# A change to a kernel

A Trainium2 kernel in raw Bass. Each change is traced through the code before it is run; then its result is given, and at the end why.

## The inputs

From the reference program:

~~~python
kernel_name = 'mk_adaln_d2_jaxref_r8_0394e6'
~~~

The reference program's inputs, by name, type and shape:

~~~text
L0_attn_inputs_q: float32 [8, 512, 128]
L0_attn_wq: float32 [128, 128]
L0_attn_bq: float32 [128]
L0_attn_aq: float32 [1]
L0_attn_wk: float32 [128, 128]
L0_attn_bk: float32 [128]
L0_attn_ak: float32 [1]
L0_attn_wv: float32 [128, 128]
L0_attn_bv: float32 [128]
L0_attn_av: float32 [1]
L0_attn_wo: float32 [128, 128]
L0_attn_bo: float32 [128]
L0_ffn_gate_w: float32 [8, 128]
L0_ffn_gate_b: float32 [8]
L0_ffn_rms_w: float32 [8]
L0_ffn_w1: float32 [8, 128, 256]
L0_ffn_b1: float32 [8, 256]
L0_ffn_w2: float32 [8, 256, 128]
L0_ffn_b2: float32 [8, 128]
L0_c: float32 [8, 128]
L0_wmod: float32 [128, 768]
L1_attn_W_q: float32 [128, 128]
L1_attn_W_k: float32 [128, 128]
L1_attn_W_v: float32 [128, 128]
L1_attn_W_o: float32 [128, 128]
L1_attn_W_down_kv: float32 [128, 32]
L1_attn_W_up_k: float32 [32, 128]
L1_attn_W_up_v: float32 [32, 128]
L1_ffn_W1: float32 [512, 128]
L1_ffn_b1: float32 [512]
L1_ffn_W2: float32 [128, 512]
L1_ffn_b2: float32 [128]
L1_ffn_scale: float32 []
L1_c: float32 [8, 128]
L1_wmod: float32 [128, 768]
~~~

## The kernel

This version passes the check below.

~~~python
import math
from itertools import zip_longest
from contextlib import ExitStack
import numpy as np
import concourse.bass as bass
from concourse import mybir
F32 = mybir.dt.float32
BF16 = mybir.dt.bfloat16
U32 = mybir.dt.uint32
ALU = mybir.AluOpType
ACT = mybir.ActivationFunctionType
AX_X = mybir.AxisListType.X
B, S, D = 8, 512, 128
H, DH = 16, 8
P = 128
NT = S // P
GH = 4
NG = H // GH
GROUPS = B * NG
HEADS = B * H
SPLITS = 3
KROWS = SPLITS * SPLITS * DH
VC = DH + 1
EX, HID = 8, 256
EU = EX * HID // P
MH = 512
MU = MH // P
LN_EPS = 1e-5
ATT_EPS = 1e-5
RMS_EPS = float(np.finfo(np.float32).eps)
NORM_EPS = 1e-6
YAT_BASE = math.sqrt(D) / math.log(1 + D)
DOT_SCALE = 1 / math.sqrt(D)
ZERO_GUARD = 1e-12
SA, CA, GA, SB, CB, GB = range(6)
LAYER = {"B": 0, "D": 1}
LAG = {"B": 3, "D": 2}
UNROLL = 8
OUT_LAG = 6
FILL = 2
PAIR = 2
TURNS = B // PAIR
class Order:
    def __init__(self, eng, sem, base):
        self.eng, self.sem, self.base, self.n = eng, sem, base, 0
    def __call__(self, ins):
        self.n += 1
        ins.then_inc(self.sem, 1)
        self.eng.wait_ge(self.sem, self.base + self.n)
OWN = {"dveA": 34, "dveC": 38, "dveE": 16, "actA": 2, "actC": 3, "actE": 1}
def own_base(eng, ph, i):
    before = sum(OWN[eng + q] * TURNS for q in "ACE"[:"ACE".index(ph)])
    return i * OWN[eng + ph] + before
SCORES0 = 2 * GH * 2 - 7
TURNED0 = 13
QUOT0 = 3
PV0 = 2
DOWN0 = 4
STACK = 2 * SPLITS * SPLITS * 16
class At:
    def __init__(self, turn, L):
        self.place = turn * 2
        self.turn = turn + LAYER[L] * (HEADS // UNROLL)
        self.group, self.head = self.turn * 2, self.turn * UNROLL
def build(nc, xT, cT, wmod, wqkv, bqkv, alpha, wo0, bo0, gwT, gb, rms, w1, b1, w2, b2,
          l1w, l1down, l1up, l1wo, mw1, mb1, mw2, mb2, scale, ident_in, blk_in, decay_in,
          parts, x1, out):
    ctx = ExitStack()
    with ctx:
        def sb(name, shape, dt=F32):
            return ctx.enter_context(nc.sbuf_tensor(name, shape, dt))
        sems = {}
        def sem(name):
            if name not in sems:
                sems[name] = ctx.enter_context(nc.semaphore(name))
            return sems[name]
        vall = sb("vall", [P, GROUPS, NT, GH, VC])
        vg = sb("vg", [P, 2, NT, GH, 32])
        oall = sb("oall", [P, GROUPS, NT, GH * DH])
        qst = sb("qst", [P, 2, GH, S], BF16)
        kst = sb("kst", [P, 2, GH, S], BF16)
        decay = sb("decay", [P, NT, S])
        big = sb("big", [P, 56 * S])
        small = sb("small", [P, 64])
        mod = sb("mod", [P, B, 12])
        mbs = sb("mbs", [P, PAIR, 12])
        ident = sb("ident", [P, P])
        mean_w = sb("mean_w", [P, P])
        ones = sb("ones", [P, P])
        blk = sb("blk", [P, P])
        wmod_sb = big[:, 46 * S:49 * S].rearrange("p (l m) -> p l m", l=2)
        c_sb = sb("c_sb", [P, 2, B])
        sil = sb("sil", [P, 4, 2, B])
        w_qkv = sb("w_qkv", [P, 3, D])
        b_qkv = sb("b_qkv", [P, 3])
        al = sb("al", [P, 3])
        s_base = sb("s_base", [P, 3])
        s_yat = sb("s_yat", [P, 3])
        wn = sb("wn", [P, 3])
        wo0_sb = sb("wo0_sb", [P, D])
        bo0_sb = sb("bo0_sb", [P, 1])
        gw_sb = sb("gw_sb", [P, EX])
        gb_sb = sb("gb_sb", [P, EX])
        rms_sb = sb("rms_sb", [P, EX])
        w1_sb = big[:, 46 * S:50 * S].rearrange("p (u c) -> p u c", u=EU)
        b1_sb = sb("b1_sb", [P, EU])
        w2_sb = big[:, 50 * S:54 * S].rearrange("p (u c) -> p u c", u=EU)
        b2_sb = sb("b2_sb", [P, EX])
        b2s = sb("b2s", [P, 1])
        l1w_sb = sb("l1w_sb", [P, 3, D])
        dn_sb = sb("dn_sb", [P, 32])
        up_sb = sb("up_sb", [32, 2, D])
        wo1_sb = sb("wo1_sb", [P, D])
        mw1_sb = sb("mw1_sb", [P, MH])
        mb1_sb = sb("mb1_sb", [P, MU])
        mw2_sb = sb("mw2_sb", [P, MU, D])
        mb2_sb = sb("mb2_sb", [P, 1])
        sc_sb = sb("sc_sb", [P, 1])
        ps = ctx.enter_context(nc.psum_tensor("ps", [P, 8, 512], F32))
        HS = NT * S
        Y = [big[:, n * HS:(n + 1) * HS] for n in range(4)]
        A = [big[:, (4 + n) * HS:(5 + n) * HS] for n in range(2)]
        PT = [big[:, (6 + 4 * n) * HS:(10 + 4 * n) * HS].rearrange("p (j t s) -> p j t s", j=GH, t=NT)
              for n in range(2)]
        class Work:
            def __init__(self, p):
                self.p = p
                self.mb = mbs[:, p, :]
                self.ev = evs[:, p]
                self.tiny = tinies[:, p, :]
                def at(*slots):
                    for n in slots:
                        yield big[:, (23 * p + n) * S:(23 * p + n + 1) * S]
                self.xb, self.xc, self.sq, self.v, self.r, self.t, self.h = at(0, 1, 2, 3, 4, 5, 6)
                self.rest, self.y = at(14, 14)
                self.q, self.k, self.vv, self.den, self.qq, self.kk, self.c, self.nv = at(7, 8, 9, 13, 15, 16, 17, 18)
                self.d = list(at(10, 11, 12))
                self.os, self.oT, self.ao, self.kv, self.lat, self.ngb = at(10, 11, 12, 10, 11, 15)
                self.g = list(at(7, 8, 9, 13))
                self.w1e, self.w2e, self.evm, self.ev2, self.res = at(15, 16, 17, 18, 12)
                pair = lambda n: big[:, (23 * p + n) * S:(23 * p + n) * S + SPLITS * S // 2].bitcast(BF16)\
                    .rearrange("p (a s) -> p a s", a=SPLITS)
                self.pq, self.pk = pair(19), pair(21)
            def bank(self, n):
                return ps[:, 4 * self.p + n, :]
            def sem(self, ph, name):
                return sem(f"{ph}{self.p}_{name}")
        tinies = sb("tinies", [P, PAIR, 32])
        evs = sb("evs", [32, PAIR, 2, P])
        work = [Work(p) for p in range(PAIR)]
        pvs = sb("pvs", [P, 2, S])
        mx = sb("mx", [P, 4, NT])
        nb = sb("nb", [P, 4, NT])
        rec = sb("rec", [P, 2, NT * GH])
        def bank(n):
            return ps[:, n, :]
        block = ctx.enter_context(nc.Block())
        def wait_apart(eng, s, value):
            if not isinstance(value, int):
                value = eng.to_reg(value)
            eng.wait_ge(sem("loaded"), LOADED)
            eng.wait_ge(s, value)
        def in_turns(*steps):
            for _ in zip_longest(*steps):
                pass
        def norm_mean(w):
            nc.tensor.matmul(w.bank(0), mean_w[:, :], w.xb, start=True, stop=True)\
              .then_inc(w.sem("N", "mean"), 1)
        def norm_var(pe, w, n):
            pe.wait_ge(w.sem("N", "sq"), n + 1)
            nc.tensor.matmul(w.bank(1), mean_w[:, :], w.sq, start=True, stop=True)\
              .then_inc(w.sem("N", "var"), 1)
        def norm_pe(pe, w, n):
            pe.wait_ge(w.sem("N", "x"), n + (1 - TURNS))
            norm_mean(w)
            yield
            norm_var(pe, w, n)
            yield
        def norm_act(act, own, w, n):
            act.wait_ge(w.sem("N", "xc"), n + 1)
            nc.scalar.activation(w.sq, w.xc, ACT.Square).then_inc(w.sem("N", "sq"), 1)
            yield
            act.wait_ge(w.sem("N", "v"), n + 1)
            own(nc.scalar.activation(w.r, w.v, ACT.Ln))
            nc.scalar.activation(w.r, w.r, ACT.Exp, scale=-0.5).then_inc(w.sem("N", "r"), 1)
            yield
        def newton(own, v, r, t):
            own(nc.vector.tensor_tensor(t, r, r, ALU.mult))
            own(nc.vector.tensor_tensor(t, t, v, ALU.mult))
            own(nc.vector.tensor_scalar(t, t, -0.5, 1.5, ALU.mult, ALU.add))
            own(nc.vector.tensor_tensor(r, r, t, ALU.mult))
        def norm_dve(dve, own, w, n, shift, gain):
            dve.wait_ge(w.sem("N", "mean"), n + 1)
            nc.vector.tensor_tensor(w.xc, w.xb, w.bank(0), ALU.subtract).then_inc(w.sem("N", "xc"), 1)
            yield
            dve.wait_ge(w.sem("N", "var"), n + 1)
            nc.vector.tensor_scalar(w.v, w.bank(1), LN_EPS, None, ALU.add).then_inc(w.sem("N", "v"), 1)
            yield
            dve.wait_ge(w.sem("N", "r"), n + 1)
            newton(own, w.v, w.r, w.t)
            own(nc.vector.tensor_tensor(w.h, w.xc, w.r, ALU.mult))
            nc.vector.tensor_scalar(w.h, w.h, w.mb[:, gain:gain + 1], w.mb[:, shift:shift + 1],
                                    ALU.mult, ALU.add).then_inc(w.sem("N", "h"), 1)
            yield
        def split(own, w, src, dst, done):
            own(nc.vector.tensor_copy(dst[:, 0, :], src))
            own(nc.vector.tensor_tensor(w.rest, src, dst[:, 0, :], ALU.subtract))
            own(nc.vector.tensor_copy(dst[:, 1, :], w.rest))
            own(nc.vector.tensor_tensor(w.rest, w.rest, dst[:, 1, :], ALU.subtract))
            nc.vector.tensor_copy(dst[:, 2, :], w.rest).then_inc(done, 1)
        def store_parts(sp, ph, layer, w, i, o):
            sp.wait_ge(w.sem(ph, ("pq", "pk")[o]), i + 1 + o)
            for a in range(SPLITS):
                dst = parts[layer, o, bass.ds(i * PAIR + w.p, 1), :, a, :, :].rearrange("o h d t -> (o h) d t")
                sp.dma_start(dst, (w.pq, w.pk)[o][:, a, :]).then_inc(w.sem(ph, "stored"), 16)
        def parts_stored(eng, ph):
            for w in work:
                eng.wait_ge(w.sem(ph, "stored"), 16 + TURNS * 2 * SPLITS * 16)
        def load_x(sp, ph, src, w, i, done):
            wait_apart(sp, done, i + 1)
            sp.dma_start(w.xb, src[:, bass.ts(i * PAIR + w.p, S)]).then_inc(w.sem("N", "load"), 16)
        def values_to_groups(own, w, i, n):
            by = w.bank(n).rearrange("p (t g j d) -> p g t j d", t=NT, g=NG, j=GH)
            for g in range(NG):
                own(nc.vector.tensor_copy(vall[:, bass.ds(i * (PAIR * NG) + (w.p * NG + g), 1), :, :, 0:DH]
                                          .rearrange("p o t j d -> p (o t) j d"), by[:, g]))
        def batch_in_pool(pool, ph, w, i, done, with_out):
            wait_apart(pool, done, i + 1)
            nc.gpsimd.tensor_copy(w.mb, mod[:, bass.ds(i * PAIR + w.p, 1), :].rearrange("p o m -> p (o m)"))\
              .then_inc(w.sem("N", "mb"), 1)
            if with_out:
                for g in range(NG):
                    nc.gpsimd.tensor_copy(
                        w.os.rearrange("p (t g c) -> p t g c", t=NT, g=NG)[:, :, g, :],
                        oall[:, bass.ds(i * (PAIR * NG) + (w.p * NG + g), 1), :, :].rearrange("p o t c -> p (o t) c"))\
                      .then_inc(w.sem(ph, "os"), 1)
        def attn_out_pe(pe, ph, w, i, n, wo):
            pe.wait_ge(w.sem(ph, "os"), i * NG + NG)
            for t in range(NT):
                last = nc.tensor.transpose(w.bank(0)[:, t * P:(t + 1) * P], w.os[:, t * P:(t + 1) * P],
                                           ident[:, :])
            last.then_inc(w.sem("O", "oT"), 1)
            yield
            pe.wait_ge(w.sem("O", "oTs"), n + 1)
            nc.tensor.matmul(w.bank(1), wo[:, :], w.oT, start=True, stop=True)\
              .then_inc(w.sem("O", "ao"), 1)
            yield
        def attn_out_dve(dve, own, ph, w, i, n, bias, gate):
            dve.wait_ge(w.sem("O", "oT"), n + 1)
            nc.vector.tensor_copy(w.oT, w.bank(0)).then_inc(w.sem("O", "oTs"), 1)
            yield
            dve.wait_ge(w.sem("N", "mb"), i + (TURNS * "ACE".index(ph) + 1))
            dve.wait_ge(w.sem("N", "load"), i * 16 + (TURNS * "ACE".index(ph) + 1) * 16)
            dve.wait_ge(w.sem("O", "ao"), n + 1)
            own(nc.vector.tensor_scalar(w.ao, w.bank(1), bias, w.mb[:, gate:gate + 1], ALU.add, ALU.mult))
            nc.vector.tensor_tensor(w.xb, w.xb, w.ao, ALU.add).then_inc(w.sem("N", "x"), 1)
            yield
        def mlp_pe(pe, ph, w, i, n, up, down):
            def rise(u):
                if u >= 2:
                    pe.wait_ge(w.sem(ph, "gelu"), i * n + (u - 1))
                nc.tensor.matmul(w.bank(u % 2), up(u), w.h, start=True, stop=True)\
                  .then_inc(w.sem(ph, "up"), 1)
            rise(0)
            rise(1)
            yield
            for u in range(n):
                if u + 2 < n:
                    rise(u + 2)
                pe.wait_ge(w.sem(ph, "gelu"), i * n + (u + 1))
                nc.tensor.matmul(w.bank(2), down(u), w.g[u % 4], start=(u == 0), stop=(u == n - 1))\
                  .then_inc(w.sem(ph, "down"), 1)
                yield
        def mlp_act(act, ph, w, i, n, bias):
            for u in range(n):
                act.wait_ge(w.sem(ph, "down"), i * n + (u + 1))
                act.wait_ge(w.sem(ph, "up"), i * n + (u + 1))
                nc.scalar.activation(w.g[u % 4], w.bank(u % 2), ACT.Gelu, bias=bias[:, u:u + 1])\
                  .then_inc(w.sem(ph, "gelu"), 1)
                yield
        def each_slot(eng, L, slot):
            for turn in range(FILL):
                for s in range(UNROLL):
                    slot(s, At(turn, L), lambda n, turn=turn: turn * UNROLL + n >= 0)
            with eng.Fori(FILL, HEADS // UNROLL) as i:
                at = At(i, L)
                for s in range(UNROLL):
                    slot(s, at, lambda n: True)
            end = At(HEADS // UNROLL, L)
            for s in range(LAG[L] + OUT_LAG):
                slot(s, end, lambda n: n < 0)
        def attn_sp(sp, L):
            src_of = [parts[LAYER[L], o].rearrange("b (g j) a d t -> (b g) j a d t", g=NG) for o in range(2)]
            with sp.Fori(0, GROUPS // 2) as i:
                for g in range(2):
                    sp.wait_ge(sem("scores"), At(i, L).head * 2 + (8 * g + 1))
                    for a in range(SPLITS):
                        for r in range(SPLITS):
                            row = (a * SPLITS + r) * DH
                            for o, st, part in ((0, qst, r), (1, kst, a)):
                                src = src_of[o][bass.ds(i * 2 + g, 1), :, part, :, :]
                                sp.dma_start(st[row:row + DH, g, :, :], src.rearrange("o j d t -> d (o j) t"))\
                                  .then_inc(sem(f"stack{g}"), 16)
        def attn_pool(pool, L):
            with pool.Fori(0, GROUPS // 2) as i:
                for g in range(2):
                    wait_apart(pool, sem("pv"), At(i, L).group + (g + 1))
                    nc.gpsimd.tensor_copy(
                        vg[:, g, :, :, 0:VC],
                        vall[:, bass.ds(i * 2 + g, 1), :, :, :].rearrange("p o t j c -> p (o t) j c"))\
                      .then_inc(sem("vg"), 1)
        def attn_pe(pe, L, wait_read):
            def scores(n, at):
                par = (n // GH) % 2
                if n % GH == 0:
                    pe.wait_ge(sem(f"stack{par}"), at.turn * STACK + STACK)
                for c in range(2):
                    wait_read(n, c, at)
                    for t in (2 * c, 2 * c + 1):
                        last = nc.tensor.matmul(bank(t), qst[:, par, n % GH, t * P:(t + 1) * P],
                                                kst[:, par, n % GH, :], start=True, stop=True)
                    last.then_inc(sem("scores"), 1)
            def transposes(n, at):
                pe.wait_ge(sem("probs"), at.head + (n + 1))
                for kt in range(NT):
                    pe.wait_ge(sem(f"evac{kt % 2}"), at.head * 2 + (2 * n + kt // 2 + 1))
                    for t in range(NT):
                        last = nc.tensor.transpose(ps[:, 4 + kt % 2, t * P:(t + 1) * P],
                                                   Y[n % 4][:, t * S + kt * P:t * S + (kt + 1) * P], ident[:, :])
                    last.then_inc(sem("turned"), 1)
            def values(n, kt, at):
                g, par = n // GH, (n // GH) % 2
                if kt == 0:
                    for k in range(2):
                        pe.wait_ge(sem(f"evac{k}"), at.head * 2 + (8 * g + 9))
                    pe.wait_ge(sem("vg"), at.group + (g + 1))
                    pe.wait_ge(sem("pvs"), at.group + (g + 1))
                for j in range(GH):
                    last = nc.tensor.matmul(ps[32 * j:32 * j + 32, 6, :], vg[:, par, kt, j, :], PT[par][:, j, kt, :],
                                            start=(kt == 0), stop=(kt == NT - 1))
                if kt == NT - 1:
                    last.then_inc(sem("pv"), 1)
            def by_token(n, at):
                g, par = n // GH, (n // GH) % 2
                pe.wait_ge(sem("pvs"), at.group + (g + 2))
                pe.wait_ge(sem("out"), at.group + (g + 1))
                for t in range(NT):
                    last = nc.tensor.transpose(ps[:, 7, t * P:(t + 1) * P], pvs[:, par, t * P:(t + 1) * P],
                                               ident[:, :])
                last.then_inc(sem("pvT"), 1)
            def slot(s, at, on):
                if on(s):
                    scores(s, at)
                n = s - LAG[L]
                if on(n):
                    transposes(n, at)
                if n % GH == 0 and on(n - 2 * GH):
                    by_token(n - 2 * GH, at)
                if on(n - GH):
                    values(n - GH, n % GH, at)
            each_slot(pe, L, slot)
        def group_out_dve(dve, L, n, at, on):
            m = n - n % GH - 2 * GH
            g, par = m // GH, (m // GH) % 2
            if n % GH == 0 and on(m):
                dve.wait_ge(sem("pv"), at.group + (g + 1 + PV0))
                nc.vector.tensor_copy(pvs[:, par, :], bank(6)).then_inc(sem("pvs"), 1)
            if n % GH == 1 and on(m):
                dve.wait_ge(sem("pvT"), at.group + (g + 1))
                by = bank(7).rearrange("p (m c) -> p m c", c=32)
                nc.vector.reciprocal(rec[:, par, :], by[:, :, DH]).then_inc(sem("rec"), 1)
                dve.wait_ge(sem("rec"), at.group + (g + 1))
                dst = oall[:, bass.ds(at.place + g, 1), :, :].rearrange("p o t (j d) -> p (o t j) d", d=DH)
                nc.vector.tensor_tensor(dst, by[:, :, 0:DH],
                                        rec[:, par, :].unsqueeze(2).broadcast_to([P, NT * GH, DH]), ALU.mult)\
                  .then_inc(sem("out"), 1)
        def attn1_act(act):
            def slot(s, at, on):
                if on(s):
                    act.wait_ge(sem("turned"), at.head * 4 + (4 * s + 1))
                    for c in range(2):
                        act.wait_ge(sem("scores"), at.head * 2 + (2 * s + c + 1 + SCORES0))
                        nc.scalar.activation(Y[s % 4][:, c * 2 * S:(c + 1) * 2 * S],
                                             ps[:, 2 * c:2 * c + 2, :].rearrange("p a s -> p (a s)"),
                                             ACT.Square).then_inc(sem("scored"), 1)
                n = s - 1
                if on(n):
                    act.wait_ge(sem("abs"), at.head + (n + 1))
                    nc.scalar.activation(A[n % 2], A[n % 2], ACT.Ln).then_inc(sem("ln"), 1)
                    act.wait_ge(sem("ln"), at.head + (n + 1))
                    nc.scalar.activation(A[n % 2], A[n % 2], ACT.Exp, scale=-2.0).then_inc(sem("inv"), 1)
                n = s - 2
                if on(n):
                    act.wait_ge(sem("bias"), at.head + (n + 1))
                    for t in range(NT):
                        sl = Y[n % 4][:, t * S:(t + 1) * S]
                        last = nc.scalar.activation(sl, sl, ACT.Exp, bias=nb[:, n % 4, t:t + 1], scale=0.5)
                    last.then_inc(sem("probs"), 1)
            each_slot(act, "B", slot)
        def attn1_dve(dve):
            def evac(n, kt, at):
                dve.wait_ge(sem("turned"), at.head * 4 + (4 * n + kt + 1 + TURNED0))
                nc.vector.tensor_copy(PT[(n // GH) % 2][:, n % GH, kt, :], bank(4 + kt % 2))\
                  .then_inc(sem(f"evac{kt % 2}"), 1)
            def slot(s, at, on):
                if on(s):
                    dve.wait_ge(sem("scored"), at.head * 2 + (2 * s + 4))
                    nc.vector.tensor_scalar(Y[s % 4], Y[s % 4], 1.0, ZERO_GUARD, ALU.subtract, ALU.subtract)\
                      .then_inc(sem("den"), 1)
                    dve.wait_ge(sem("den"), at.head + (s + 1))
                    nc.vector.tensor_scalar(A[s % 2].bitcast(U32), Y[s % 4].bitcast(U32), 0x7fffffff, None,
                                            ALU.bitwise_and).then_inc(sem("abs"), 1)
                n, m = s - 1, s - 3
                group_out_dve(dve, "B", m, at, on)
                if on(m):
                    evac(m, 0, at)
                    evac(m, 1, at)
                for t in range(NT):
                    if on(n):
                        if t == 0:
                            wait_apart(dve, sem("inv"), at.head + (n + 1))
                        sl = slice(t * S, (t + 1) * S)
                        nc.vector.tensor_tensor_reduce(out=Y[n % 4][:, sl], in0=Y[n % 4][:, sl], in1=A[n % 2][:, sl],
                                                       scale=-1.0, scalar=-3e38, op0=ALU.mult, op1=ALU.max,
                                                       accum_out=mx[:, n % 4, t:t + 1]).then_inc(sem("quot"), 1)
                    if on(m) and t in (1, 2):
                        evac(m, t + 1, at)
                if on(n):
                    dve.wait_ge(sem("quot"), at.head * 4 + (4 * n + 4 + QUOT0))
                    nc.vector.tensor_scalar(nb[:, n % 4, :], mx[:, n % 4, :], -0.5, None, ALU.mult)\
                      .then_inc(sem("bias"), 1)
            each_slot(dve, "B", slot)
        def attn2_act(act):
            def slot(s, at, on):
                for t in range(NT):
                    n = s - 1
                    if on(n):
                        if t == 0:
                            act.wait_ge(sem("bias"), at.head + (n + 1))
                        sl = Y[n % 4][:, t * S:(t + 1) * S]
                        ins = nc.scalar.activation(sl, sl, ACT.Exp, bias=nb[:, n % 4, t:t + 1], scale=DOT_SCALE)
                        if t == NT - 1:
                            ins.then_inc(sem("probs"), 1)
                    n = s - 2
                    if on(n) and t % 2:
                        act.wait_ge(sem("turned"), at.head * 4 + (4 * n + t + 1 + TURNED0))
                        nc.scalar.activation(PT[(n // GH) % 2][:, n % GH, t, :], bank(5), ACT.Copy)\
                          .then_inc(sem("evac1"), 1)
            each_slot(act, "D", slot)
        def attn2_dve(dve):
            def slot(s, at, on):
                for t in range(NT):
                    if on(s):
                        if t == 0:
                            dve.wait_ge(sem("turned"), at.head * 4 + (4 * s + 1))
                        wait_apart(dve, sem("scores"), at.head * 2 + (2 * s + t // 2 + 1 + SCORES0))
                        nc.vector.tensor_tensor_reduce(out=Y[s % 4][:, t * S:(t + 1) * S], in0=bank(t),
                                                       in1=decay[:, t, :],
                                                       scale=1.0, scalar=-3e38, op0=ALU.mult, op1=ALU.max,
                                                       accum_out=mx[:, s % 4, t:t + 1]).then_inc(sem("quot"), 1)
                    n = s - 2
                    if on(n) and t % 2 == 0:
                        dve.wait_ge(sem("turned"), at.head * 4 + (4 * n + t + 1 + TURNED0))
                        nc.vector.tensor_copy(PT[(n // GH) % 2][:, n % GH, t, :], bank(4)).then_inc(sem("evac0"), 1)
                if on(s):
                    dve.wait_ge(sem("quot"), at.head * 4 + (4 * s + 4 + QUOT0))
                    nc.vector.tensor_scalar(nb[:, s % 4, :], mx[:, s % 4, :], -DOT_SCALE, None, ALU.mult)\
                      .then_inc(sem("bias"), 1)
                group_out_dve(dve, "D", s - 2, at, on)
            each_slot(dve, "D", slot)
        loads = [(c_sb[:, :, :], cT), (wmod_sb[:, :, :], wmod), (mean_w[:, :], blk_in[:, 0, :]),
                 (ident[:, :], ident_in), (blk[:, :], blk_in[:, 1, :]), (ones[:, :], blk_in[:, 2, :]),
                 (w_qkv[:, :, :], wqkv), (b_qkv[:, :], bqkv), (al[:, :], alpha.partition_broadcast(P)),
                 (decay[:, :, :], decay_in), (wo0_sb[:, :], wo0), (bo0_sb[:, :], bo0), (gw_sb[:, :], gwT),
                 (gb_sb[:, :], gb.partition_broadcast(P)), (rms_sb[:, :], rms.partition_broadcast(P)),
                 (b1_sb[:, :], b1), (b2_sb[:, :], b2),
                 (l1w_sb[:, :, :], l1w), (dn_sb[:, :], l1down), (up_sb[:, :, :], l1up), (wo1_sb[:, :], l1wo),
                 (mw1_sb[:, :], mw1), (mb1_sb[:, :], mb1), (mw2_sb[:, :, :], mw2), (mb2_sb[:, :], mb2),
                 (sc_sb[:, :], scale.partition_broadcast(P))]
        LOADED = 16 * len(loads)
        @block.sync
        def _(sp):
            for dst, src in loads:
                sp.dma_start(dst, src).then_inc(sem("loaded"), 16)
            sp.wait_ge(sem("modps"), 1)
            with sp.Fori(0, TURNS) as i:
                for w in work:
                    load_x(sp, "A", xT, w, i, w.sem("A", "pk"))
                for o in range(2):
                    for w in work:
                        store_parts(sp, "A", 0, w, i, o)
            parts_stored(sp, "A")
            sp.wait_ge(sem("zeros"), 4)
            attn_sp(sp, "B")
            sp.wait_ge(sem("out"), GROUPS + 1)
            sp.dma_start(w1_sb, w1).then_inc(sem("experts"), 16)
            sp.dma_start(w2_sb, w2).then_inc(sem("experts"), 16)
            with sp.Fori(0, TURNS) as i:
                for w in work:
                    wait_apart(sp, w.sem("C", "xst"), i * 16 + 16)
                    load_x(sp, "C", xT, w, i, w.sem("C", "pk"))
                for w in work:
                    sp.wait_ge(w.sem("N", "x"), i * 2 + 2)
                    sp.dma_start(x1[:, bass.ts(i * PAIR + w.p, S)], w.xb).then_inc(w.sem("C", "xst"), 16)
                for o in range(2):
                    for w in work:
                        store_parts(sp, "C", 1, w, i, o)
            parts_stored(sp, "C")
            for w in work:
                sp.wait_ge(w.sem("C", "xst"), 16 + 16 * TURNS)
            attn_sp(sp, "D")
            sp.wait_ge(sem("out"), 2 * GROUPS + 1)
            with sp.Fori(0, TURNS) as i:
                for w in work:
                    load_x(sp, "E", x1, w, i, w.sem("E", "res"))
                for w in work:
                    sp.wait_ge(w.sem("E", "res"), i + 2)
                    sp.dma_start(out[:, bass.ts(i * PAIR + w.p, S)], w.res).then_inc(w.sem("E", "outd"), 16)
            for w in work:
                sp.wait_ge(w.sem("E", "outd"), 16 + 16 * TURNS)
        @block.gpsimd
        def _(pool):
            first = [("scored", 2), ("quot", QUOT0), ("turned", TURNED0), ("scores", SCORES0), ("pv", PV0),
                     ("pvs", 1), ("out", 1), ("evac0", 1), ("evac1", 1)]
            for p in range(PAIR):
                first += [(f"A{p}_pk", 1), (f"C{p}_pk", 1), (f"E{p}_res", 1), (f"A{p}_stored", 16),
                          (f"C{p}_stored", 16), (f"C{p}_xst", 16), (f"E{p}_outd", 16),
                          (f"C{p}_down", DOWN0), (f"E{p}_down", DOWN0)]
            for n, (name, count) in enumerate(first):
                nc.gpsimd.memset(small[:, n:n + 1], 0.0).then_inc(sem(name), count)
            nc.gpsimd.memset(s_base[:, :], YAT_BASE).then_inc(sem("base"), 1)
            nc.gpsimd.memset(vg[:, :, :, :, :], 0.0).then_inc(sem("zeros"), 1)
            nc.gpsimd.memset(vall[:, :, :, :, DH:VC], 1.0).then_inc(sem("zeros"), 1)
            pool.wait_ge(sem("loaded"), LOADED)
            pool.wait_ge(sem("base"), 1)
            nc.gpsimd.tensor_tensor(s_yat[:, :], s_base[:, :], al[:, :], ALU.pow).then_inc(sem("yat"), 1)
            pool.wait_ge(sem("mod"), 1)
            with pool.Fori(0, TURNS) as i:
                for w in work:
                    batch_in_pool(pool, "A", w, i, w.sem("A", "pk"), False)
            for w in work:
                pool.wait_ge(w.sem("A", "pk"), TURNS + 1)
            pool.wait_ge(sem("zeros"), 4)
            attn_pool(pool, "B")
            pool.wait_ge(sem("out"), GROUPS + 1)
            with pool.Fori(0, TURNS) as i:
                for w in work:
                    batch_in_pool(pool, "C", w, i, w.sem("C", "pk"), True)
            for w in work:
                pool.wait_ge(w.sem("C", "pk"), TURNS + 1)
            attn_pool(pool, "D")
            pool.wait_ge(sem("out"), 2 * GROUPS + 1)
            with pool.Fori(0, TURNS) as i:
                for w in work:
                    batch_in_pool(pool, "E", w, i, w.sem("E", "res"), True)
        def first_guess(act, own, ready, v, r, done, i):
            act.wait_ge(ready, i + 1)
            own(nc.scalar.activation(r, v, ACT.Ln))
            nc.scalar.activation(r, r, ACT.Exp, scale=-0.5).then_inc(done, 1)
        def a_act(act, w, i):
            own = Order(act, w.sem("N", "act"), own_base("act", "A", i))
            yield from norm_act(act, own, w, i)
            act.wait_ge(w.sem("N", "h"), i + 1)
            nc.scalar.activation(w.sq, w.h, ACT.Square).then_inc(w.sem("A", "h2"), 1)
            act.wait_ge(w.sem("A", "dot"), i + 1)
            for j in range(3):
                nc.scalar.activation(w.d[j], w.bank(1 + j), ACT.Square).then_inc(w.sem("A", "d2"), 1)
            yield
            act.wait_ge(w.sem("A", "qkv"), i * 3 + 1)
            nc.scalar.activation(w.qq, w.q, ACT.Square).then_inc(w.sem("A", "qq"), 1)
            act.wait_ge(w.sem("A", "qkv"), i * 3 + 2)
            nc.scalar.activation(w.kk, w.k, ACT.Square).then_inc(w.sem("A", "qq"), 1)
            yield
            first_guess(act, own, w.sem("A", "nv"), w.nv, w.c, w.sem("A", "c"), i)
            assert own.n == OWN["actA"]
        def c_act(act, w, i):
            own = Order(act, w.sem("N", "act"), own_base("act", "C", i))
            yield from norm_act(act, own, w, i * 2 + TURNS)
            first_guess(act, own, w.sem("C", "ms"), w.tiny[:, 0:4], w.tiny[:, 4:8], w.sem("C", "rms"), i)
            yield
            act.wait_ge(w.sem("C", "lm"), i + 1)
            nc.scalar.activation(w.t[:, 32:64], w.t[:, 0:32], ACT.Exp, scale=2.0).then_inc(w.sem("C", "le"), 1)
            yield
            yield from mlp_act(act, "C", w, i, EU, b1_sb)
            yield from norm_act(act, own, w, i * 2 + (TURNS + 1))
            assert own.n == OWN["actC"]
        def e_act(act, w, i):
            own = Order(act, w.sem("N", "act"), own_base("act", "E", i))
            yield from norm_act(act, own, w, i + 3 * TURNS)
            yield from mlp_act(act, "E", w, i, MU, mb1_sb)
            assert own.n == OWN["actE"]
        @block.scalar
        def _(act):
            act.wait_ge(sem("loaded"), LOADED)
            nc.scalar.preload_act_table_set("natural_log_exp_and_others")
            nc.scalar.activation(sil[:, 0], c_sb[:, :, :], ACT.Exp, scale=-1.0).then_inc(sem("sil_e"), 1)
            with act.Fori(0, TURNS) as i:
                in_turns(*(a_act(act, w, i) for w in work))
            attn1_act(act)
            with act.Fori(0, TURNS) as i:
                nc.scalar.preload_act_table_set("natural_log_exp_and_others")
                in_turns(*(c_act(act, w, i) for w in work))
            nc.scalar.preload_act_table_set("natural_log_exp_and_others")
            attn2_act(act)
            with act.Fori(0, TURNS) as i:
                nc.scalar.preload_act_table_set("natural_log_exp_and_others")
                in_turns(*(e_act(act, w, i) for w in work))
        def a_pe(pe, w, i):
            pe.wait_ge(w.sem("N", "load"), i * 16 + 16)
            norm_mean(w)
            yield
            norm_var(pe, w, i)
            yield
            pe.wait_ge(w.sem("N", "h"), i + 1)
            for j in range(3):
                last = nc.tensor.matmul(w.bank(1 + j), w_qkv[:, j, :], w.h, start=True, stop=True)
            last.then_inc(w.sem("A", "dot"), 1)
            pe.wait_ge(w.sem("A", "h2"), i + 1)
            nc.tensor.matmul(w.bank(0), ones[:, :], w.sq, start=True, stop=True).then_inc(w.sem("A", "n2"), 1)
            yield
            pe.wait_ge(w.sem("A", "s2"), i + 1)
            nc.tensor.matmul(w.bank(0), blk[:, :], w.qq, start=True, stop=True).then_inc(w.sem("A", "nn"), 1)
            pe.wait_ge(w.sem("A", "qkv"), i * 3 + 3)
            for t in range(NT):
                last = nc.tensor.transpose(w.bank(1)[:, t * P:(t + 1) * P], w.vv[:, t * P:(t + 1) * P], ident[:, :])
            last.then_inc(w.sem("A", "vt"), 1)
        def c_pe(pe, w, i):
            yield from attn_out_pe(pe, "C", w, i, i, wo0_sb)
            yield from norm_pe(pe, w, i * 2 + TURNS)
            pe.wait_ge(w.sem("N", "h"), i * 2 + (TURNS + 1))
            for t in range(NT):
                last = nc.tensor.matmul(w.bank(2)[:, t * EX:(t + 1) * EX], w.h[:, t * P:(t + 1) * P], gw_sb[:, :],
                                        start=True, stop=True)
            last.then_inc(w.sem("C", "lg"), 1)
            yield
            pe.wait_ge(w.sem("C", "ng"), i + 1)
            for t in range(NT):
                last = nc.tensor.matmul(w.bank(3)[:, t * P:(t + 1) * P],
                                        w.tiny[:, 12 + t:13 + t].broadcast_to([P, P]), ident[:, :],
                                        start=True, stop=True)
            last.then_inc(w.sem("C", "ngb"), 1)
            yield
            pe.wait_ge(sem("experts"), 32)
            yield from mlp_pe(pe, "C", w, i, EU, lambda u: w1_sb[:, u, :], lambda u: w2_sb[:, u, :])
            yield from norm_pe(pe, w, i * 2 + (TURNS + 1))
            pe.wait_ge(w.sem("N", "h"), i * 2 + (TURNS + 2))
            nc.tensor.matmul(w.bank(3), l1w_sb[:, 1, :], w.h, start=True, stop=False)
            nc.tensor.matmul(w.bank(3), l1w_sb[:, 2, :], w.h, start=False, stop=True).then_inc(w.sem("C", "kv"), 1)
            nc.tensor.matmul(w.bank(2), l1w_sb[:, 0, :], w.h, start=True, stop=True).then_inc(w.sem("C", "qp"), 1)
            yield
            pe.wait_ge(w.sem("C", "kvs"), i + 1)
            nc.tensor.matmul(w.bank(0)[0:32, :], dn_sb[:, :], w.kv, start=True, stop=True).then_inc(w.sem("C", "lat"), 1)
            yield
            pe.wait_ge(w.sem("C", "lats"), i + 1)
            nc.tensor.matmul(w.bank(1), up_sb[:, 0, :], w.lat[0:32, :], start=True, stop=True)
            for t in range(NT):
                last = nc.tensor.matmul(w.bank(3)[:, t * P:(t + 1) * P], w.lat[0:32, t * P:(t + 1) * P],
                                        up_sb[:, 1, :], start=True, stop=True)
            last.then_inc(w.sem("C", "rec"), 1)
        def e_pe(pe, w, i):
            yield from attn_out_pe(pe, "E", w, i, i + TURNS, wo1_sb)
            yield from norm_pe(pe, w, i + 3 * TURNS)
            pe.wait_ge(w.sem("N", "h"), i + (3 * TURNS + 1))
            for k in range(2):
                last = nc.tensor.transpose(w.bank(2)[0:32, k * P:(k + 1) * P], w.h[:, 1 + k:33 + k], ident[:, :])
            last.then_inc(w.sem("E", "rows"), 1)
            yield
            pe.wait_ge(w.sem("E", "ev"), i + 1)
            nc.tensor.matmul(w.bank(3), w.ev[:, 1, :], w.evm[0:32, :], start=True, stop=True)
            for t in range(MU):
                last = nc.tensor.matmul(w.bank(2)[:, t * P:(t + 1) * P], w.ev[:, 1, :],
                                        w.ev2[0:32, t * P:(t + 1) * P], start=True, stop=True)
            last.then_inc(w.sem("E", "delta"), 1)
            yield
            pe.wait_ge(w.sem("E", "weights"), i + 1)
            yield from mlp_pe(pe, "E", w, i, MU, lambda u: w.w1e[:, u * P:(u + 1) * P],
                              lambda u: w.w2e[:, u * P:(u + 1) * P])
        @block.tensor
        def _(pe):
            pe.wait_ge(sem("sil"), 1)
            for l in range(2):
                for m in range(6):
                    last = nc.tensor.matmul(ps[:, 0, (6 * l + m) * B:(6 * l + m + 1) * B],
                                            wmod_sb[:, l, m * D:(m + 1) * D], sil[:, 3, l, :], start=True, stop=True)
            last.then_inc(sem("modps"), 1)
            pe.wait_ge(sem("wsq"), 1)
            for j in range(3):
                last = nc.tensor.matmul(ps[:, 4, j:j + 1], work[0].d[0][:, j * D:(j + 1) * D], ones[:, 0:1],
                                        start=True, stop=True)
            last.then_inc(sem("wn"), 1)
            pe.wait_ge(sem("wns"), 1)
            with pe.Fori(0, TURNS) as i:
                in_turns(*(a_pe(pe, w, i) for w in work))
            pe.wait_ge(sem("zeros"), 4)
            attn_pe(pe, "B", lambda n, c, at: pe.wait_ge(sem("scored"), at.head * 2 + (2 * n + c + 1)))
            with pe.Fori(0, TURNS) as i:
                in_turns(*(c_pe(pe, w, i) for w in work))
            attn_pe(pe, "D", lambda n, c, at: pe.wait_ge(sem("quot"), at.head * 4 + (4 * n + 2 * c + 1)))
            with pe.Fori(0, TURNS) as i:
                in_turns(*(e_pe(pe, w, i) for w in work))
        def a_dve(dve, w, i):
            own = Order(dve, w.sem("N", "dve"), own_base("dve", "A", i))
            dve.wait_ge(w.sem("N", "mb"), i + 1)
            dve.wait_ge(w.sem("N", "load"), i * 16 + 16)
            yield from norm_dve(dve, own, w, i, SA, CA)
            dve.wait_ge(w.sem("A", "n2"), i + 1)
            dve.wait_ge(w.sem("A", "d2"), i * 3 + 3)
            for j, dst in enumerate((w.q, w.k, w.vv)):
                own(nc.vector.tensor_scalar(w.den, w.bank(0), wn[:, j:j + 1], None, ALU.add))
                own(nc.vector.scalar_tensor_tensor(w.y, w.bank(1 + j), -2.0, w.den, ALU.mult, ALU.add))
                own(nc.vector.reciprocal(w.den, w.y))
                own(nc.vector.tensor_tensor(w.y, w.d[j], w.den, ALU.mult))
                nc.vector.tensor_scalar(dst, w.y, b_qkv[:, j:j + 1], s_yat[:, j:j + 1],
                                        ALU.add, ALU.mult).then_inc(w.sem("A", "qkv"), 1)
            dve.wait_ge(w.sem("A", "qq"), i * 2 + 2)
            nc.vector.tensor_tensor(w.qq, w.qq, w.kk, ALU.add).then_inc(w.sem("A", "s2"), 1)
            yield
            dve.wait_ge(w.sem("A", "nn"), i + 1)
            nc.vector.tensor_scalar(w.nv, w.bank(0), ATT_EPS, 0.5, ALU.add, ALU.mult)\
              .then_inc(w.sem("A", "nv"), 1)
            dve.wait_ge(w.sem("A", "vt"), i + 1)
            values_to_groups(own, w, i, 1)
            yield
            dve.wait_ge(w.sem("A", "c"), i + 1)
            newton(own, w.nv, w.c, w.t)
            own(nc.vector.tensor_tensor(w.q, w.q, w.c, ALU.mult))
            dve.wait_ge(w.sem("A", "stored"), i * (2 * SPLITS * 16) + 16)
            split(own, w, w.q, w.pq, w.sem("A", "pq"))
            dve.wait_ge(w.sem("A", "pq"), i + 1)
            split(own, w, w.k, w.pk, w.sem("A", "pk"))
            assert own.n == OWN["dveA"]
        def c_dve(dve, w, i):
            own = Order(dve, w.sem("N", "dve"), own_base("dve", "C", i))
            yield from attn_out_dve(dve, own, "C", w, i, i, bo0_sb[:, 0:1], GA)
            yield from norm_dve(dve, own, w, i * 2 + TURNS, SB, CB)
            lg = w.t[:, 0:32].rearrange("p (t e) -> p t e", e=EX)
            l2 = w.t[:, 32:64].rearrange("p (t e) -> p t e", e=EX)
            tiny = w.tiny
            by_expert = lambda v: v[:, :].unsqueeze(1).broadcast_to([P, NT, EX])
            by_token = lambda c: tiny[:, c:c + NT].unsqueeze(2).broadcast_to([P, NT, EX])
            dve.wait_ge(w.sem("C", "lg"), i + 1)
            own(nc.vector.tensor_tensor(lg, w.bank(2)[:, 0:32].rearrange("p (t e) -> p t e", e=EX),
                                        by_expert(gb_sb), ALU.add))
            own(nc.vector.tensor_tensor(l2, lg, lg, ALU.mult))
            own(nc.vector.reduce_sum(tiny[:, 8:12], l2, axis=AX_X))
            nc.vector.tensor_scalar(tiny[:, 0:4], tiny[:, 8:12], 1 / EX, RMS_EPS, ALU.mult, ALU.add)\
              .then_inc(w.sem("C", "ms"), 1)
            yield
            dve.wait_ge(w.sem("C", "rms"), i + 1)
            newton(own, tiny[:, 0:4], tiny[:, 4:8], tiny[:, 16:20])
            own(nc.vector.tensor_tensor(lg, lg, by_token(4), ALU.mult))
            own(nc.vector.tensor_tensor(lg, lg, by_expert(rms_sb), ALU.mult))
            own(nc.vector.reduce_max(tiny[:, 8:12], lg, axis=AX_X))
            nc.vector.tensor_tensor(lg, lg, by_token(8), ALU.subtract).then_inc(w.sem("C", "lm"), 1)
            yield
            dve.wait_ge(w.sem("C", "le"), i + 1)
            own(nc.vector.reduce_sum(tiny[:, 16:20], l2, axis=AX_X))
            own(nc.vector.tensor_scalar(tiny[:, 16:20], tiny[:, 16:20], NORM_EPS, 1.0, ALU.mult, ALU.add))
            nc.vector.reciprocal(tiny[:, 12:16], tiny[:, 16:20]).then_inc(w.sem("C", "ng"), 1)
            yield
            dve.wait_ge(w.sem("C", "ngb"), i + 1)
            own(nc.vector.tensor_copy(w.ngb, w.bank(3)))
            yield
            dve.wait_ge(w.sem("C", "down"), i * EU + (EU + DOWN0))
            own(nc.vector.tensor_scalar(w.y, w.bank(2), b2s[:, 0:1], None, ALU.add))
            own(nc.vector.tensor_tensor(w.y, w.y, w.ngb, ALU.mult))
            nc.vector.scalar_tensor_tensor(w.xb, w.y, w.mb[:, GB:GB + 1], w.xb, ALU.mult, ALU.add)\
              .then_inc(w.sem("N", "x"), 1)
            yield
            yield from norm_dve(dve, own, w, i * 2 + (TURNS + 1), 6 + SA, 6 + CA)
            dve.wait_ge(w.sem("C", "kv"), i + 1)
            nc.vector.tensor_copy(w.kv, w.bank(3)).then_inc(w.sem("C", "kvs"), 1)
            yield
            dve.wait_ge(w.sem("C", "lat"), i + 1)
            nc.vector.tensor_copy(w.lat[0:32, :], w.bank(0)[0:32, :]).then_inc(w.sem("C", "lats"), 1)
            dve.wait_ge(w.sem("C", "qp"), i + 1)
            dve.wait_ge(w.sem("C", "stored"), i * (2 * SPLITS * 16) + 16)
            split(own, w, w.bank(2), w.pq, w.sem("C", "pq"))
            dve.wait_ge(w.sem("C", "pq"), i + 1)
            yield
            dve.wait_ge(w.sem("C", "rec"), i + 1)
            values_to_groups(own, w, i, 3)
            split(own, w, w.bank(1), w.pk, w.sem("C", "pk"))
            assert own.n == OWN["dveC"]
        def e_dve(dve, w, i):
            own = Order(dve, w.sem("N", "dve"), own_base("dve", "E", i))
            yield from attn_out_dve(dve, own, "E", w, i, i + TURNS, 0.0, 6 + GA)
            yield from norm_dve(dve, own, w, i + 3 * TURNS, 6 + SB, 6 + CB)
            dve.wait_ge(w.sem("E", "rows"), i + 1)
            own(nc.vector.tensor_copy(w.ev, w.bank(2)[0:32, 0:2 * P].rearrange("p (k c) -> p k c", k=2)))
            for m in range(MU):
                own(nc.vector.tensor_scalar(w.evm[0:32, m * P:(m + 1) * P], w.ev[:, 0, :],
                                            ident[0:32, 2 * m:2 * m + 1], None, ALU.mult))
            turned = w.ev[:, 0, :].rearrange("p (r t) -> p t r", t=MU)
            for m in range(MU):
                dst = w.ev2[0:32, :].rearrange("p (t i r) -> p t i r", t=MU, i=MU)[:, :, m, :]
                ins = nc.vector.tensor_scalar(dst, turned, ident[0:32, 2 * MU + 2 * m:2 * MU + 2 * m + 1],
                                              None, ALU.mult)
                if m < MU - 1:
                    own(ins)
                else:
                    ins.then_inc(w.sem("E", "ev"), 1)
            yield
            dve.wait_ge(w.sem("E", "delta"), i + 1)
            own(nc.vector.scalar_tensor_tensor(w.w1e, w.bank(3), sc_sb[:, 0:1], mw1_sb[:, :], ALU.mult, ALU.add))
            nc.vector.scalar_tensor_tensor(w.w2e, w.bank(2), sc_sb[:, 0:1],
                                           mw2_sb[:, :, :].rearrange("p u d -> p (u d)"), ALU.mult, ALU.add)\
              .then_inc(w.sem("E", "weights"), 1)
            yield
            dve.wait_ge(w.sem("E", "down"), i * MU + (MU + DOWN0))
            own(nc.vector.tensor_scalar(w.y, w.bank(2), mb2_sb[:, 0:1], w.mb[:, 6 + GB:7 + GB], ALU.add, ALU.mult))
            dve.wait_ge(w.sem("E", "outd"), i * 16 + 16)
            nc.vector.tensor_tensor(w.res, w.y, w.xb, ALU.add).then_inc(w.sem("E", "res"), 1)
            assert own.n == OWN["dveE"]
        @block.vector
        def _(dve):
            nc.vector.memset(qst[:, :, :, :], 0.0).then_inc(sem("zeros"), 1)
            nc.vector.memset(kst[:, :, :, :], 0.0).then_inc(sem("zeros"), 1)
            dve.wait_ge(sem("loaded"), LOADED)
            own = Order(dve, sem("P_dve"), 0)
            dve.wait_ge(sem("sil_e"), 1)
            own(nc.vector.tensor_scalar(sil[:, 1], sil[:, 0], 1.0, None, ALU.add))
            own(nc.vector.reciprocal(sil[:, 2], sil[:, 1]))
            nc.vector.tensor_tensor(sil[:, 3], c_sb[:, :, :], sil[:, 2], ALU.mult).then_inc(sem("sil"), 1)
            nc.vector.tensor_tensor(work[0].d[0][:, 0:3 * D].rearrange("p (j d) -> p j d", j=3), w_qkv[:, :, :],
                                    w_qkv[:, :, :], ALU.mult).then_inc(sem("wsq"), 1)
            dve.wait_ge(sem("modps"), 1)
            own(nc.vector.tensor_copy(mod[:, :, :].rearrange("p b m -> p m b"),
                                      ps[:, 0, 0:12 * B].rearrange("p (m b) -> p m b", b=B)))
            for m in (CA, CB, 6 + CA, 6 + CB):
                own(nc.vector.tensor_scalar(mod[:, :, m], mod[:, :, m], 1.0, None, ALU.add))
            for m in (GA, GB, 6 + GA, 6 + GB):
                g, size, sign = mod[:, :, m], tinies[:, 0, 0:B], tinies[:, 0, B:2 * B]
                own(nc.vector.tensor_scalar(size, g, -1.0, 0.25, ALU.mult, ALU.max))
                own(nc.vector.tensor_tensor(size, size, g, ALU.max))
                own(nc.vector.tensor_scalar(sign, g, 0.0, 2.0, ALU.is_ge, ALU.mult))
                own(nc.vector.tensor_scalar(sign, sign, -1.0, None, ALU.add))
                own(nc.vector.tensor_tensor(g, size, sign, ALU.mult))
            nc.vector.reduce_sum(b2s[:, :], b2_sb[:, :], axis=AX_X).then_inc(sem("mod"), 1)
            dve.wait_ge(sem("wn"), 1)
            nc.vector.tensor_scalar(wn[:, :], ps[:, 4, 0:3], ATT_EPS, None, ALU.add).then_inc(sem("wns"), 1)
            dve.wait_ge(sem("mod"), 1)
            dve.wait_ge(sem("wns"), 1)
            dve.wait_ge(sem("yat"), 1)
            with dve.Fori(0, TURNS) as i:
                in_turns(*(a_dve(dve, w, i) for w in work))
            attn1_dve(dve)
            with dve.Fori(0, TURNS) as i:
                in_turns(*(c_dve(dve, w, i) for w in work))
            attn2_dve(dve)
            with dve.Fori(0, TURNS) as i:
                in_turns(*(e_dve(dve, w, i) for w in work))
def kernel(**inputs):
    import concourse.bacc as bacc
    from concourse.bass_utils import run_bass_kernel_spmd
    a = {k: np.asarray(v) for k, v in inputs.items()}
    col = lambda v: np.ascontiguousarray(v.reshape(-1, 1))
    d = np.arange(D)
    i = np.arange(S, dtype=np.float32)
    decay = np.exp(-np.float32(0.01) * np.abs(i[:, None] - i[None, :])).astype(np.float32)
    consts = np.stack([np.full((D, D), 1 / D), d[:, None] // DH == d[None, :] // DH, np.ones((D, D))],
                      axis=1).astype(np.float32)
    lay = {
        "xT": a["L0_attn_inputs_q"].reshape(B * S, D).T,
        "cT": np.stack([a["L0_c"].T, a["L1_c"].T], axis=1),
        "wmod": np.stack([a["L0_wmod"], a["L1_wmod"]], axis=1),
        "wqkv": np.stack([a["L0_attn_wq"], a["L0_attn_wk"], a["L0_attn_wv"]], axis=1),
        "bqkv": np.stack([a["L0_attn_bq"], a["L0_attn_bk"], a["L0_attn_bv"]], axis=1),
        "alpha": np.concatenate([a["L0_attn_aq"], a["L0_attn_ak"], a["L0_attn_av"]]),
        "wo0": a["L0_attn_wo"], "bo0": col(a["L0_attn_bo"]),
        "gwT": a["L0_ffn_gate_w"].T, "gb": a["L0_ffn_gate_b"], "rms": a["L0_ffn_rms_w"],
        "w1": a["L0_ffn_w1"].transpose(1, 0, 2).reshape(D, EU, P),
        "b1": a["L0_ffn_b1"].reshape(EU, P).T,
        "w2": a["L0_ffn_w2"].reshape(EU, P, D).transpose(1, 0, 2),
        "b2": a["L0_ffn_b2"].T,
        "l1w": np.stack([a["L1_attn_W_q"], a["L1_attn_W_k"], a["L1_attn_W_v"]], axis=1),
        "l1down": a["L1_attn_W_down_kv"],
        "l1up": np.stack([a["L1_attn_W_up_k"], a["L1_attn_W_up_v"]], axis=1),
        "l1wo": a["L1_attn_W_o"],
        "mw1": a["L1_ffn_W1"].T, "mb1": a["L1_ffn_b1"].reshape(MU, P).T,
        "mw2": a["L1_ffn_W2"].T.reshape(MU, P, D).transpose(1, 0, 2), "mb2": col(a["L1_ffn_b2"]),
        "scale": a["L1_ffn_scale"].reshape(1),
        "ident_in": np.eye(P, dtype=np.float32),
        "blk_in": consts,
        "decay_in": decay.reshape(NT, P, S).transpose(1, 0, 2),
    }
    nc = bacc.Bacc("TRN2", target_bir_lowering=False, num_devices=1)
    arrays, args = {}, {}
    for name, v in lay.items():
        arrays[f"in_{name}"] = np.ascontiguousarray(v)
        args[name] = nc.dram_tensor(f"in_{name}", v.shape, mybir.dt.from_np(v.dtype), kind="ExternalInput").ap()
    x1 = nc.dram_tensor("x1", (D, B * S), F32, kind="Internal").ap()
    parts = nc.dram_tensor("parts", (2, 2, B, H, SPLITS, DH, S), BF16, kind="Internal").ap()
    out = nc.dram_tensor("out_0", (D, B * S), F32, kind="ExternalOutput").ap()
    build(nc, parts=parts, x1=x1, out=out, **args)
    r = run_bass_kernel_spmd(nc, [arrays], core_ids=[0])
    return np.ascontiguousarray(r.results[0]["out_0"].T).reshape(B, S, D)
~~~

## The check

Each version is built for the chip and then run in the instruction-level simulator with its race detector on. The run must end, and the outputs must be finite and agree with the reference within bounds. A version can fail by a data race, a semaphore race, a deadlock, NaN or inf, wrong values, a read of memory that it has not written, or a refusal by the build. The simulator fills memory that was never written with NaN and refuses most reads of bytes that still belong to an earlier tile. The race detector takes semaphore waits and drains, with what follows from them, as order. Queue order serves between TensorE's matmuls and transposes, except in the row-tile case below; on another engine it does not order a compute instruction's write after an earlier compute instruction's read, whatever the distance. It also counts as data races, when nothing orders them, two engines on one PSUM bank and 32-partition quadrant, reads included; two matmuls from different row tiles of one tiling mode into one bank and quadrant; and two Pool instructions in which different Q7 cores both read or both write the same 16 partitions, the cores being counted from each operand's start partition. A wait on an engine's compute instruction covers its earlier compute instructions. Most reads of SBUF or PSUM bytes last written under another tensor's name are refused, padding included.

## Change 1, to the kernel above

~~~diff
--- before.py
+++ after.py
@@ -278,7 +278,7 @@
                 nc.scalar.activation(w.g[u % 4], w.bank(u % 2), ACT.Gelu, bias=bias[:, u:u + 1])\
                   .then_inc(w.sem(ph, "gelu"), 1)
                 yield
-        def each_slot(eng, L, slot):
+        def each_slot(eng, L, slot, late=0):
             for turn in range(FILL):
                 for s in range(UNROLL):
                     slot(s, At(turn, L), lambda n, turn=turn: turn * UNROLL + n >= 0)
@@ -287,7 +287,7 @@
                 for s in range(UNROLL):
                     slot(s, at, lambda n: True)
             end = At(HEADS // UNROLL, L)
-            for s in range(LAG[L] + OUT_LAG):
+            for s in range(LAG[L] + OUT_LAG + late):
                 slot(s, end, lambda n: n < 0)
         def attn_sp(sp, L):
             src_of = [parts[LAYER[L], o].rearrange("b (g j) a d t -> (b g) j a d t", g=NG) for o in range(2)]
@@ -320,9 +320,10 @@
                         last = nc.tensor.matmul(bank(t), qst[:, par, n % GH, t * P:(t + 1) * P],
                                                 kst[:, par, n % GH, :], start=True, stop=True)
                     last.then_inc(sem("scores"), 1)
-            def transposes(n, at):
-                pe.wait_ge(sem("probs"), at.head + (n + 1))
-                for kt in range(NT):
+            def transposes(n, kts, at):
+                if kts[0] == 0:
+                    pe.wait_ge(sem("probs"), at.head + (n + 1))
+                for kt in kts:
                     pe.wait_ge(sem(f"evac{kt % 2}"), at.head * 2 + (2 * n + kt // 2 + 1))
                     for t in range(NT):
                         last = nc.tensor.transpose(ps[:, 4 + kt % 2, t * P:(t + 1) * P],
@@ -349,16 +350,18 @@
                                                ident[:, :])
                 last.then_inc(sem("pvT"), 1)
             def slot(s, at, on):
+                n = s - LAG[L] - 1
+                if on(n):
+                    transposes(n, (0, 1), at)
                 if on(s):
                     scores(s, at)
-                n = s - LAG[L]
                 if on(n):
-                    transposes(n, at)
+                    transposes(n, (2, 3), at)
                 if n % GH == 0 and on(n - 2 * GH):
                     by_token(n - 2 * GH, at)
                 if on(n - GH):
                     values(n - GH, n % GH, at)
-            each_slot(pe, L, slot)
+            each_slot(pe, L, slot, 1)
         def group_out_dve(dve, L, n, at, on):
             m = n - n % GH - 2 * GH
             g, par = m // GH, (m // GH) % 2
~~~

### Trace

1. Hunks in order.
- `each_slot` gains `late=0`, lengthening only the closing loop `range(LAG[L] + OUT_LAG + late)`.
- `transposes(n, kts, at)` waits on `probs` only when `kts[0] == 0`, and handles only the listed `kt`. It touches banks 4 and 5, `Y`, `evac0/1` and `turned`.
- The PE `slot` now uses `n = s - LAG[L] - 1`. Its order is transposes 0,1, then `scores(s)`, then transposes 2,3, `by_token`, `values`. It is called with `late=1`. ACT and DVE slots are unchanged.

2. Closing loop. In B, PE runs s = 0..9, so n = s-4 ends at 5. Before, s = 0..8 with n = s-3 also ended at 5. In D, s = 0..8 and n = s-3 ends at 5, as before. Each head is turned once (4 increments), so the bases `at.head * 4` stay exact: 128 heads give 512 for B. Scores run for `on(s)`, which is false throughout the closing loop. The counts close.

3. Is the missing `probs` wait for (2,3) a hole? The (0,1) call for the same n and the same `on(n)` sits earlier in the same PE slot and waits `probs`. Closed.

4. Banks 4 and 5: kt=2 waits `evac0` ≥ 2n+2. With the initial 1, that means kt=0 of head n has been copied out. kt=0 waits 2n+1, which is everything of heads below n. No transpose overwrites an unread bank.

5. Does B still move? Take PE slot s.
- Transposes(s-4,(0,1)) need probs(s-4) from ACT slot s-2, which rests on bias(s-4) from DVE slot s-3.
- `scores(s)` waits `scored` ≥ 2s+c+1. With the initial 2, this is the Square of head s-1, half c.
- That Square waits `turned` ≥ 4(s-1)+1. With the initial 13, this means head s-5 is fully turned, which PE did in slot s-1.
- Transposes(s-4,(2,3)) need evac(s-4,0) and evac(s-4,1). DVE slot s-1 issues these directly after den/abs of head s-1 and `group_out_dve`, and they need only kts 0 and 1.
- DVE's evac 2 and 3 of head s-4 wait for the later half. `scores(s)` does not depend on them, because the `scored` increments come from ACT.

No cycle appears here.

6. B, end of the group path. `values` for group g now ends in PE slot 4g+11, at n = 4g+7. The DVE copy of bank 6 is at its n = s-3 = 4g+8, which is DVE slot 4g+11, before evac(4g+8). PE reaches that last `values` after transposes(4g+7,(2,3)), which need only evac 0 and 1 from DVE slot 4g+10. `by_token(g)` comes in PE slot 4g+12 and DVE awaits `pvT` in slot 4g+12. Transposes(4g+8,(2,3)) before it need evac from DVE slot 4g+11. This closes without a cycle.

7. PT reuse in B and D. Group g+2's first evacuation awaits `turned` of head 4g+8. That transpose follows the last `values` of group g in PE order, since it opens the next PE slot. The Trainium skill's TensorE page states that MATMULs start and complete in program order, so the `turned` wait covers that read. No race.

8. Now D, where DVE both reads the score banks and evacuates bank 4. The read wait is `sem("quot")` ≥ `at.head * 4 + (4 * n + 2 * c + 1)`. With the initial `QUOT0` = 3, `scores(s)` with c=1 needs 4s+3 = 3 + 4(s-1) + 4. So all four `tensor_tensor_reduce` of head s-1 must be done, t=3 included.

9. What precedes that t=3 reduce on DVE? In DVE slot s-1, the loop at t=2 issues the reduce for t=2 and then, with n = (s-1)-2 = s-3, waits `turned` ≥ 4n + 3 + 13. It then copies bank 4. Only after that does t=3 start. So t=3 of head s-1 needs transpose kt=2 of head s-3.

10. Where is kt=2 of head s-3 on PE now? n = s - LAG["D"] - 1 = s-3, so it belongs to PE slot s and sits in the (2,3) half, behind `scores(s)`. Does that form a cycle? Numbers for the first trip that reaches it, offsets relative to D's bases (head 128, `quot` base 512, `turned` base 512):
- PE slots 0..2 issue scores 0, 1, 2. n is -3, -2, -1, so `on(n)` is false for turn 0 and nothing is turned.
- DVE slots 0 and 1 do eight reduces: `quot` = 3+8 = 11. Their n is negative, so there is no evac. ACT slot 1 gives probs(0).
- PE slot 3: transposes(0,(0,1)) run, `turned` = 13+2 = 15. Then `scores(3)`, c=0, waits `quot` ≥ 13.
- DVE slot 2: reduce t=0 (`quot` 12), evac0 waits `turned` ≥ 0+0+1+13 = 14, met. Reduce t=1 (13) releases c=0. Reduce t=2 (14). Then the t=2 evac waits `turned` ≥ 0+2+1+13 = 16, with `turned` at 15.
- PE `scores(3)`, c=1, waits `quot` ≥ 12+2+1 = 15, with `quot` at 14.

11. Can anything else supply either increment? After the `first` memsets, only PE transposes raise `turned`, and kt=2 lies behind the blocked PE wait. In D only the DVE reduces raise `quot`, and t=3 lies behind the blocked DVE wait. ACT in slot 2 waits `turned` ≥ 17 for kt=3 and raises neither. The cycle is closed on every schedule.

12. Did the old order avoid this? There, kt=2 of head s-3 belonged to PE slot s-1, wholly before `scores(s)`, so the wait in DVE slot s-1 was met. The extra slot of delay plus the split creates the cycle, and only in D. In B, ACT empties the score banks, so DVE's evac order is not on that path.

13. Remaining places: the `late` tail and the semaphores shared from B to D showed no fault. No new operand, shape or memory is involved. Whatever runs before D (prologue, A, B, C) keeps its order, and no earlier race was found. The forecast is a hang at the start of the second attention: PE at `scores(3)` half 1 waiting on `quot`, DVE at the kt=2 evacuation of head 0 waiting on `turned`.

Verdict before the run: it deadlocks (chance of passing: 2 in 100).

### Result

The version deadlocked.

~~~text
DeadlockException: Deadlock detected!
simulate(): machine quiescent with 38 timeline(s) still parked — deadlock:
  core 0 I-1576: parked on SemWait { wait: SyncWait { sync_type: semaphore, id: 132, ant_name: Some("turned"), wait_mode: sem_ge_imm, wait_value: Some(529), wait_reg: None }, receive_overhead_ns: 8 }
  core 0 I-3150: parked on SemWait { wait: SyncWait { sync_type: semaphore, id: 131, ant_name: Some("quot"), wait_mode: sem_ge_imm, wait_value: Some(527), wait_reg: None }, receive_overhead_ns: 29 }
[cut]
~~~

## Trying a fix

Steps 10 and 11 hold: `quot` 527 (I-3150) is 512+15, PE at `scores(3)`, c=1; `turned` 529 (I-1576) is 512+17, ACT's kt=3 wait. DVE's 528 is likely cut. D's kt=2 must precede c=1; between the halves, the interleaving survives.

~~~diff
--- before.py
+++ after.py
@@ -311,14 +311,13 @@
                       .then_inc(sem("vg"), 1)
         def attn_pe(pe, L, wait_read):
-            def scores(n, at):
+            def scores(n, c, at):
                 par = (n // GH) % 2
-                if n % GH == 0:
+                if n % GH == 0 and c == 0:
                     pe.wait_ge(sem(f"stack{par}"), at.turn * STACK + STACK)
-                for c in range(2):
-                    wait_read(n, c, at)
-                    for t in (2 * c, 2 * c + 1):
-                        last = nc.tensor.matmul(bank(t), qst[:, par, n % GH, t * P:(t + 1) * P],
-                                                kst[:, par, n % GH, :], start=True, stop=True)
-                    last.then_inc(sem("scores"), 1)
+                wait_read(n, c, at)
+                for t in (2 * c, 2 * c + 1):
+                    last = nc.tensor.matmul(bank(t), qst[:, par, n % GH, t * P:(t + 1) * P],
+                                            kst[:, par, n % GH, :], start=True, stop=True)
+                last.then_inc(sem("scores"), 1)
             def transposes(n, kts, at):
                 if kts[0] == 0:
@@ -354,8 +353,9 @@
                 if on(n):
                     transposes(n, (0, 1), at)
-                if on(s):
-                    scores(s, at)
-                if on(n):
-                    transposes(n, (2, 3), at)
+                for c in range(2):
+                    if on(s):
+                        scores(s, c, at)
+                    if on(n) and c == (1 if L == "B" else 0):
+                        transposes(n, (2, 3), at)
                 if n % GH == 0 and on(n - 2 * GH):
                     by_token(n - 2 * GH, at)
~~~

In D, c=0 needs only reduces 0 and 1 of head s-1, which DVE issues before its kt=2 wait. The later transposes need the kt=0 and kt=1 copies, both reachable by then, and they release DVE's t=3 reduce for c=1. B's order and all counts stay. The risk is D's group path, never yet run with PE a slot later; recounting `pv`, `pvs`, `pvT` and `out` closes it. Chance of passing: 91 in 100.

The patched version passed the check.

The run confirms that D ends and that B still holds; the patched version was not run on a chip. The patch cures the fault and undoes nothing else. It gives up, in D, having `scores` c=1 queued ahead of `transposes(n, (2, 3), at)`; c=0 still lies between the halves. "D's kt=2 must precede c=1" holds only while DVE copies kt=2 of head s-3 ahead of its t=3 reduce.

## Why change 1 failed

In-order queues and the code's counts decide the case: a transpose that DVE awaits in `attn2_dve` may not stand on PE behind scores that await a later DVE reduce. Before the change, kt=2 of head s-3 stood in PE slot s-1, ahead of `scores(s)`, so DVE's wait could always be met. The Trainium skill's page on debugging hangs names an unsatisfiable set of semaphore waits as a cause of hangs, so a chip would hang too (not run).

The trace in hindsight. The forecast of a hang was right. Steps 10 and 11 decided it, and they hold. One clause of step 13 is false: B does not keep its order, since the new `slot` splits and delays PE's transposes in B too, as steps 5 and 6 themselves assume. The forecast does not rest on that clause. The failing run got through B, as steps 5 and 6 argued, and the patched version, which keeps B's split and delay, passed. Its D keeps the delay as well, so the delay by one slot was not at fault by itself, but only together with the place of the later half behind both halves of `scores(s)`. The pass showed no second fault.

To carry over. When a shared schedule is delayed and split for two phases, check each phase separately: where one engine both drains the score banks and evacuates the transposes, a transpose its queue waits for must not sit behind scores that need that same engine's later reduce.
